# A change to a kernel

A Trainium2 kernel in raw Bass. Each change is traced through the code before it is run; then its result is given, and at the end why.

## The inputs

From the reference program:

~~~python
kernel_name = 'mk_seq_postln_d2_jaxref_r8_9afc93'
~~~

The reference program's inputs, by name, type and shape:

~~~text
L0_attn_hidden_states: float32 [4, 512, 256]
L0_attn_w_qkv: float32 [256, 768]
L0_attn_b_qkv: float32 [768]
L0_attn_w_out: float32 [256, 256]
L0_attn_b_out: float32 [256]
L0_ffn_amp_w: float32 [256, 256]
L0_ffn_amp_b: float32 [256]
L0_ffn_ph_w: float32 [256, 256]
L0_ffn_ph_b: float32 [256]
L0_ffn_ent_w: float32 [2, 256, 1024]
L0_ffn_ent_b: float32 [2, 1024]
L0_ffn_ent_pw: float32 [2, 1024, 256]
L0_ffn_ent_pb: float32 [2, 256]
L0_ffn_path_w: float32 [2, 2, 256, 256]
L0_ffn_path_b: float32 [2, 2, 256]
L0_ffn_phase: float32 [2, 2, 256]
L0_ffn_ln3_g: float32 [2, 256]
L0_ffn_ln3_b: float32 [2, 256]
L0_ffn_ln4_g: float32 [2, 256]
L0_ffn_ln4_b: float32 [2, 256]
L1_attn_cos: float32 [512, 16]
L1_attn_sin: float32 [512, 16]
L1_attn_Wq: float32 [256, 256]
L1_attn_Wk: float32 [256, 256]
L1_attn_Wv: float32 [256, 256]
L1_attn_Wo: float32 [256, 256]
L1_ffn_W1: float32 [6, 1024, 256]
L1_ffn_B1: float32 [6, 1024]
L1_ffn_W2: float32 [6, 256, 1024]
L1_ffn_B2: float32 [6, 256]
L1_ffn_LN_G: float32 [5, 256]
L1_ffn_LN_B: float32 [5, 256]
~~~

## The kernel

This version passes the check below. Parts that the changes do not touch are left out, as marked.

~~~python
from contextlib import ExitStack
import math
import numpy as np
import concourse.bass as bass
from concourse import mybir
ALU = mybir.AluOpType
ACT = mybir.ActivationFunctionType
F32 = mybir.dt.float32
F32R = mybir.dt.float32r
I32 = mybir.dt.int32
P = 128
B, S, D = 4, 512, 256
RT = S // P
KC = D // P
NT = B * RT
H, DH = 16, 16
PAIRS = H // 2
SLOT = 64
# ... lines 19 to 23 left out
FC = HID // P
# ... lines 25 to 31 left out
B_COL = G_COL + (BLOCKS - 1) * KC
# ... lines 33 to 130 left out
def put(nc, name, offset, column, shape, dt=F32, partitions=P):
    return nc.alloc_sbuf_tensor_at(name, [partitions, *shape], dt, offset=offset + 4 * column).ap()
def sems(stack, nc, names, of=""):
    return {n: stack.enter_context(nc.semaphore(of + n)) for n in names.split()}
def build(nc, A, out):
    g = Shared()
    top = ExitStack()
    with top:
        g.ps = top.enter_context(nc.psum_tensor("ps", [P, 8, 512], F32))
# ... lines 140 to 160 left out
        g.half = g.x_b.rearrange("p (b n) d -> p b (n d)", b=B).rearrange("p b (c s) -> p b c s", c=KC)
# ... lines 162 to 175 left out
        g.wave = sems(top, nc, "v_warm a_trig v_turns v_h a_hh v_gated g_zero v_c p_lin v_mv g_scale g_chain a_norm p_T a_th v_tl a_l1 v_l1 v_chain "
                      "v_scale v_mean a_root v_center g_eps", "wave_")
        g.second = sems(top, nc, "blocks_in b2_in g_ones p_unit a_exp a_v v_unit p_kv v_bd p_num v_att v_z p_attT a_atth v_attl "
                        "p_proj v_sum g_whole g_xa x3_out0 x3_out1 p_T a_xh v_xl a_w1 v_w1", "second_")
        g.feed = sems(top, nc, "p_T a_T v_T a_w v_w p_hid a_g v_gl p_out v_sum v_norm g_mul g_res g_bb "
# ... lines 181 to 194 left out
        g.small = place(top, nc, "small", 20 * D - 80)
# ... lines 196 to 231 left out
    for p, r, kind, arg in WORK_AT:
        if kind in PREVIOUS:
# ... lines 234 to 238 left out
    for p, r, kind, arg in {"first": FIRST_AT, "loop": (), "last": LAST_AT}[when]:
# ... lines 240 to 255 left out
class Uses:
    def __init__(self, before, per_entry, after):
        self.before, self.after = before, after
        self.lists = {when: per_entry(when) for when in ("first", "loop", "last")}
    def number(self, i, when, key):
        if when == "before":
            return self.before.index(key) + 1
        if when == "first":
            return len(self.before) + self.lists["first"].index(key) + 1
        start = len(self.before) + len(self.lists["first"])
        if when == "after":
            return start + (B - 2) * len(self.lists["loop"]) + len(self.lists["last"]) + self.after.index(key) + 1
        return (i - 1) * len(self.lists["loop"]) + start + self.lists[when].index(key) + 1
WORK = Uses([], lambda when: list(work_table(when).values()), [])
EXCHANGE = Uses([("neg", 0)], exchange_list, [("group", -1)])
def attention0(nc, A, g, top):
    ps, ident, ident_r, xn = g.ps, g.ident, g.ident_r, g.xn
    x_in, x_res = g.hs[:, 0, :, :], g.hs[:, 1, :, :]
    GROUPS = H // 4
    UH = H // 2
    UC = 3 * D // 2
    UP = UH // 2
    COLS = [S - P * i for i in range(RT)]
# ... lines 279 to 285 stand in the diff
    wqkv_l = put(nc, "wqkv_l", g.early, 6 * D, [KC, 3 * D], F32R)
    x_h = put(nc, "x_h", g.early, 12 * D, [KC, S], F32R)
    x_l = put(nc, "x_l", g.early, 16 * D, [KC, S], F32R)
    raw_path = put(nc, "raw_path", g.early, 0, [4, KC, D])
    raw_gate = put(nc, "raw_gate", g.early, 8 * D, [KC, 2 * D])
# ... lines 291 to 295 left out
    qkv = put(nc, "qkv", g.heads, 0, [RT, UC])
    q_stack = put(nc, "q_stack", g.heads, 6 * D, [UH, SLOT], F32R)
    k_stack = put(nc, "k_stack", g.keys, 0, [UH, SLOT], F32R)
    heads_T = g.heads_T
    wout_h = put(nc, "wout_h", g.small, HALF, [KC, D], F32R)
    wout_l = put(nc, "wout_l", g.small, HALF + 512, [KC, D], F32R)
    q_mask = put(nc, "q_mask", g.small, 1040, [S])
# ... lines 303 to 308 stand in the diff
    mod, ent_pb = g.x_a[:, 12:16, :], g.x_a[:, 8:10, :]
    ent_t = ([g.w2_raw[:, m, :] for m in range(MC0)],
             [(g.xn[:, 1, :, :], g.hs[:, 0, :, :])[m // 4][:, m % 4, :] for m in range(MC0)])
    raw_pw = (g.w1_raw[:, :, :].rearrange("p c (m d) -> p (c m) d", d=D), raw_pw1)
    raw_l1 = g.w2_raw[:, :, :].rearrange("p (n c) d -> p n c d", c=KC)
    mod_dram = nc.dram_tensor("wave_mod", (4 * D,), F32, kind="Internal").ap()
    out_T = put(nc, "out_T", g.small, 2864, [S])
    neg_max = put(nc, "neg_max", g.small, 3376, [P], F32R)
    top_score = g.top_score
    neg_rows = put(nc, "neg_rows", g.small, 3504, [2, P], F32R, 2 * RT)
    inv = put(nc, "inv", g.small, 0, [RT, 4])
    att = put(nc, "att", g.small, 3760, [RT, D])
    spare = att_h[:, :, :].rearrange("p a d -> p (a d)")
    stacks = ((q_stack, k_stack),
              (spare[:, 0:UH * SLOT].rearrange("p (h n) -> p h n", n=SLOT),
               spare[:, UH * SLOT:2 * UH * SLOT].rearrange("p (h n) -> p h n", n=SLOT)))
# ... lines 325 to 329 left out
    work, outputs, exchange = ps[:, 5, :], ps[:, 6, :], ps[:, 7, :]
    block = g.block = top.enter_context(nc.Block())
    def tile_number(i, half, t):
        return RT * (2 * i + half) + t
    def entries(eng, entry):
        entry(0, "first")
# ... lines 336 to 341 left out
        at = SG_COL + (st - 1) * KC + c
        return g.bias_col[:, at:at + 1]
    HEADS_DONE = WORK.number(B - 2, "loop", ("project", (3, RT - 1))) if B > 2 else 0
    def wait(eng, sem, count):
        if not isinstance(count, int) or count > 0:
            eng.wait_ge(sem, count)
    @block.sync
    def _(sp):
# ... lines 350 to 365 left out
        for name, at, n in (("L0_ffn_amp_b", 0, 2), ("L0_ffn_ph_b", 2, 2)):
            sp.dma_start(bias_rows[at:at + n, :],
                         A[name].rearrange("(c p) -> c p", p=P)).then_inc(s["small_in"], 16)
        for name, at, n in (("L0_ffn_ent_b", 4, 2 * MC0), ("L1_ffn_B1", 20, BLOCKS * FC),
                            ("L1_ffn_LN_G", G_COL, (BLOCKS - 1) * KC), ("L1_ffn_LN_B", B_COL, (BLOCKS - 1) * KC)):
# ... lines 371 to 386 left out
        def max_row(i, when, pair):
            sp.wait_ge(s["ex_read"], EXCHANGE.number(i, when, ("neg", pair)) + 1)
            p = pair % PAIRS
            for o in range(2):
                row = o * SLOT + 3 * DH
                sp.dma_start(heads_T[row:row + 1, p // UP, 0, p % UP, :].bitcast(F32).rearrange("o (t c) -> o t c", t=RT),
                             neg_rows[o * RT:(o + 1) * RT, p % 2, :].bitcast(F32)
                             ).then_inc(s[f"m_row{p % 2}"], 16)
        def entry(i, when):
# ... lines 396 to 398 left out
            for p in range(PAIRS):
                if p < PAIRS - 1 or when != "last":
                    max_row(i, when, p + 1)
                if p == 4 and when != "first":
                    sp.wait_ge(s["work_read"], WORK.number(i, when, ("out", 1)) + 1)
                    sp.dma_start(x_res, x_dram[:, i, :, :]).then_inc(s["xres_in"], 16)
                if p == 5 and when == "last":
                    sp.wait_ge(s["p_work"], WORK.number(i, when, ("entangle", (0, 1))))
                    for n, name in enumerate(("L1_attn_Wq", "L1_attn_Wk", "L1_attn_Wv", "L1_attn_Wo")):
                        sp.dma_start(raw_l1[:, n, :, :], A[name + "_T"].rearrange("(c p) n -> p c n", p=P)
                                     ).then_inc(s["l1_in"], 16)
        max_row(-1, "before", 0)
# ... lines 411 to 416 stand in the diff
        def heads_of(t):
            return qkv[:, t, :].rearrange("p (h c d) -> p h c d", h=UH, c=3)
        def rotate(i, when, half, t):
            n = tile_number(i, half, t)
            if when == "before":
                pool.wait_ge(s["first_v"], n + 1)
            else:
                pool.wait_ge(s["work_read"], WORK.number(i, when, ("project", (half, t))) + 1)
            wait(pool, s["g_rope"], n)
# ... lines 426 to 434 left out
            pool.tensor_tensor(r, by_cos, by_sin, ALU.add).then_inc(s["g_rope"], 1)
        def values(half, t):
            u = half % 2
            pool.tensor_copy(val[:, t, u * UH:(u + 1) * UH, 0:DH], heads_of(t)[:, :, 2, :]
                             ).then_inc(s["g_val"], 1)
        def select(i, p, r):
            pool.wait_ge(s["a_exp"], 2 * ((i * PAIRS + p) * RT + r + 1))
            diagonal = probs[:, p % 2, :, OFF[J_ORDER[r]]:OFF[J_ORDER[r]] + P]
            pool.affine_select(diagonal, diagonal, [[0, 2], [1, P]], ALU.is_ge, 0.0, base=0,
                               channel_multiplier=-1).then_inc(s["g_sel"], 1)
        def stack_low(i, half, t):
            pool.wait_ge(s["a_stack"], tile_number(i, half, t) + 1)
# ... lines 447 to 449 left out
            pool.tensor_tensor(k_stack[:, :, 2 * DH:3 * DH], heads[:, :, 1, :],
                            k_stack[:, :, 0:DH].bitcast(F32), ALU.subtract).then_inc(s["stack_low"], 1)
        def keep(b, t, last=False):
            if t == 0:
                if last:
                    pool.wait_ge(s["work_read"], WORK.number(B - 1, "last", ("offset", 2)) + 1)
                pool.wait_ge(s["v_norm"], b + 2)
# ... lines 457 to 459 left out
            if t == RT - 1:
                ins.then_inc(s["g_x1"], 1)
# ... lines 462 to 467 left out
        def entry(i, when):
            table = work_table(when)
            for p in range(PAIRS):
                for r in range(RT):
# ... lines 472 to 477 left out
                    for half, t in VALUES_AT.get((p, r), ()):
                        if of_entry(when, half):
                            if t == 0:
                                wait(pool, s["p_out"], i * GROUPS + (half - 1) * GROUPS // 2)
# ... lines 482 to 489 left out
        for t in range(RT):
            if t == 2:
                pool.wait_ge(s["wsplit_h"], 3)
                pool.tensor_tensor(wout_l[:, :, :], raw_out, wout_h[:, :, :].bitcast(F32),
                                   ALU.subtract).then_inc(s["g_wout"], 1)
# ... lines 495 to 503 left out
    def _(act):
# ... lines 505 to 508 left out
        def weights_high(u):
            cols = slice(u * UC, (u + 1) * UC)
            act.wait_ge(s[f"qkv_in{u}"], 16)
            act.activation(wqkv_h[:, :, cols], raw_qkv[:, :, cols], ACT.Copy).then_inc(s["wsplit_h"], 1)
        def high(i, when, kind, arg):
            act.wait_ge(s["p_work"], WORK.number(i, when, (kind, arg)))
            if kind == "x_T":
                act.activation(x_h[:, arg, :], work, ACT.Copy).then_inc(s["a_xT"], 1)
            elif kind == "att_T":
                act.activation(att_h[:, arg, :], work, ACT.Copy).then_inc(s["a_attT"], 1)
            else:
                act.activation(g.xT_h[:, i - 1, arg, :], work, ACT.Copy).then_inc(s["a_nT"], 1)
        def stack_high(i, half, t, pair=stacks[0]):
            q_s, k_s = pair
            act.wait_ge(s["g_rope"], tile_number(i, half, t) + 1)
            heads = qkv[:, t, :].rearrange("p (h c d) -> p h c d", h=UH, c=3)
            act.activation(q_s.rearrange("p h (n d) -> p h n d", d=DH)[:, :, 0:3:2, :],
                           bcast(heads[:, :, 0, :], 2, [P, UH, 2, DH]), ACT.Copy)
            act.activation(k_s.rearrange("p h (n d) -> p h n d", d=DH)[:, :, 0:2, :],
                           bcast(heads[:, :, 1, :], 2, [P, UH, 2, DH]), ACT.Copy).then_inc(s["a_stack"], 1)
        def copy_k(i, when, half, t):
            u = half % 2
            act.wait_ge(s["p_work"], WORK.number(i, when, ("stack", (half, t))))
            act.activation(heads_T[:, u, 1, :, t * P:(t + 1) * P],
                           work.rearrange("p (b c) -> p b c", c=P), ACT.Copy).then_inc(s["work_read"], 1)
        def copy_q(i, when, half, t):
            u = half % 2
# ... lines 536 to 541 stand in the diff
                act.wait_ge(s["p_score"], ((i * PAIRS + p) * RT + r) * 2 + o + 1)
                act.activation(probs[:, p % 2, o, OFF[j]:OFF[j] + COLS[j]],
                               ps[:, score_bank(r, o), 0:COLS[j]], ACT.Exp).then_inc(s["a_exp"], 1)
        def matrix_high(st):
            src = raw_path[:, MATRIX_AT[st], :, :]
            act.wait_ge(s["v_matrix"], MATRIX_NUMBER[st])
            if st == 0:
                ins = act.activation(g.stage_w_h[:, st, :, :], src, ACT.Copy)
            else:
                for c in range(KC):
                    ins = act.activation(g.stage_w_h[:, st, c, :], src[:, c, :], ACT.Copy, scale=row_gain(st, c))
            ins.then_inc(s["a_split"], 1)
        def gate_weights_high():
            act.wait_ge(s["gate_in"], 32)
            act.wait_ge(s["stack_low"], tile_number(B - 1, 1, RT - 1) + 1)
            act.wait_ge(s["g_val"], 2 * RT * B)
            act.activation(g.gate_h, raw_gate, ACT.Copy).then_inc(s["a_gate_h"], 1)
# ... lines 559 to 566 left out
        def copy_outputs(i, when, q, use):
            act.wait_ge(s["p_out"], i * GROUPS + q + 1)
            act.wait_ge(s["p_ex"], EXCHANGE.number(i, when, use))
            act.activation(out_T[:, :], outputs, ACT.Copy).then_inc(s["a_out"], 1)
        def entry(i, when):
            table = work_table(when)
            for p in range(PAIRS):
                for r in range(RT):
                    exponentials(i, p, r)
                    if when == "last" and p * RT + r < len(raw_loads):
                        act.wait_ge(s["p_work"], HEADS_DONE)
                        dst, src, name = raw_loads[p * RT + r]
                        act.dma_start(dst, src).then_inc(s[name], 16)
                    if r == 2 and p % 2 == 0 and (p or when != "first"):
                        copy_outputs(i, when, p // 2 - 1, ("neg", p + 1))
                    kind, arg = table.get((p, r), (None, None))
                    if kind == "stack":
                        copy_k(i, when, *arg)
# ... lines 585 to 590 stand in the diff
                        gate_weights_high()
                    if when == "last" and (p, r) in MATRIX_HIGH_AT:
                        matrix_high(MATRIX_HIGH_AT[p, r])
        def first_copies(t):
            act.wait_ge(s["first_s"], t + 1)
            for n, bank in zip((1, 0), first_banks[t]):
                act.activation(heads_T[:, 0, n, :, t * P:(t + 1) * P], ps[:, bank, :].rearrange("p (b c) -> p b c", c=P),
                               ACT.Copy).then_inc(s["first_copied"], 1)
        weights_high(0)
        for c in range(KC):
            act.wait_ge(s["first_T"], c + 1)
            act.activation(x_h[:, c, :], ps[:, c, :], ACT.Copy).then_inc(s["a_xT"], 1)
# ... lines 603 to 605 left out
        act.activation(wave_phase[:, 3, :], wave_phase[:, 1, :], ACT.Sin).then_inc(s["a_sin"], 1)
        act.wait_ge(s["mask_v"], 1)
        for t in range(RT):
            if t >= 2:
                act.wait_ge(s["first_s"], t - 1)
# ... lines 611 to 616 stand in the diff
        stack_high(-1, 3, 0)
        act.activation(wave_phase[:, 2, 0:1], wave_phase[:, 3, 0:1], ACT.Exp)
        act.wait_ge(s["g_wout"], 1)
        entries(act, entry)
        copy_outputs(B - 1, "last", GROUPS - 1, ("group", GROUPS - 2))
        for n in range(4):
            gate_function(act, g, n)
        for c in range(KC):
            act.wait_ge(s["p_tail"], c + 1)
            act.activation(att_h[:, c, :], ps[:, c, :], ACT.Copy).then_inc(s["a_attT"], 1)
# ... lines 627 to 631 left out
        for n in range(2):
            ins = act.activation(g.stage_c_hl[:, n:STAGES:2, :], g.stage_c[:, 1 - n:STAGES:2, :], ACT.Copy)
        ins.then_inc(s["a_c"], 1)
        for c in range(KC):
            act.wait_ge(s["p_tail"], 5 + c)
            act.activation(g.xT_h[:, B - 1, c, :], ps[:, 2 + c, :], ACT.Copy).then_inc(s["a_nT"], 1)
# ... lines 638 to 640 left out
    def _(pe):
        def max_pass(i, p, t, unit_at):
            if p % UP == 0:
                if unit_at[1] == "before":
                    pe.wait_ge(s["first_copied"], 2 * (t + 1))
                else:
                    key = ("stack", (1 if p else 2, t))
                    pe.wait_ge(s["work_read"], WORK.number(*unit_at, key) + 1)
                    pe.wait_ge(s["ex_read"], EXCHANGE.number(*unit_at, key) + 1)
            for o in range(2):
                n = (i * PAIRS + p) * 2 * RT + 2 * t + o
                rows = slice(o * SLOT, (o + 1) * SLOT)
                pe.wait_ge(s["v_max"], n + 1)
                pe.matmul(ps[:, o, 0:(t + 1) * P], heads_T[rows, p // UP, 0, p % UP, t * P:(t + 1) * P],
                          heads_T[rows, p // UP, 1, p % UP, 0:(t + 1) * P], start=True, stop=True).then_inc(s["p_max"], 1)
        def score_pass(i, p, r):
# ... lines 657 to 659 left out
            wait(pe, s["a_exp"], ((i * PAIRS + p) * RT + r) * 2 - (0 if r == 0 else 1))
            for o in range(2):
                rows = slice(o * SLOT, (o + 1) * SLOT)
                pe.matmul(ps[:, score_bank(r, o), 0:COLS[j]], heads_T[rows, p // UP, 1, p % UP, j * P:(j + 1) * P],
                          heads_T[rows, p // UP, 0, p % UP, j * P:S], start=True, stop=True).then_inc(s["p_score"], 1)
        def value_pass(i, q, r):
            j = J_ORDER[r]
            if r == 0:
                pe.wait_ge(s["a_out"], i * GROUPS + q + 1)
                if q % 2 == 0:
                    pe.wait_ge(s["g_val"], 2 * RT * i + (q // 2 + 1) * RT)
            pe.wait_ge(s["g_sel"], (i * PAIRS + 2 * q + 1) * RT + r + 1)
# ... lines 672 to 676 left out
            if r == RT - 1:
                mm.then_inc(s["p_out"], 1)
        def max_rows(i, when, p, pair):
            pe.wait_ge(s["v_neg"], pair + 3)
            pe.wait_ge(s["ex_read"], EXCHANGE.number(i, when, ("neg", p)))
            pe.transpose(exchange[:, 0:P].bitcast(F32R), neg_max[:, :], ident_r[:, :]).then_inc(s["p_ex"], 1)
        def transpose_outputs(i, when, q):
            pe.wait_ge(s["a_out"], i * GROUPS + q + 2)
            pe.wait_ge(s["ex_read"], EXCHANGE.number(i, when, ("group", q if when != "after" else -1)))
# ... lines 686 to 697 stand in the diff
            for p in range(UP):
                mm = pe.transpose(bank[:, p * P:(p + 1) * P].bitcast(F32R),
                                  heads[:, 2 * p:2 * p + 2, :].rearrange("p a b -> p (a b)"), ident_r[:, :])
            return mm
        def project_out(bank, half):
            for t in (2 * half, 2 * half + 1):
                n = 0
                for c in range(KC):
                    for x, w in ((att_h, wout_h), (att_h, wout_l), (att_l, wout_h)):
                        mm = pe.matmul(bank[:, (t % 2) * D:(t % 2 + 1) * D],
                                       x[:, c, t * P:(t + 1) * P], w[:, c, :], start=(n == 0), stop=(n == 5))
                        n += 1
            return mm
        def use_work(i, when, kind, arg):
            if (kind, arg) == ("stack", (1, 1)) and when != "last":
                pe.wait_ge(s["ex_read"], EXCHANGE.number(i, when, (kind, arg)))
# ... lines 714 to 720 stand in the diff
            elif kind == "out":
                mm = project_out(work, arg)
            elif kind == "bias":
                pe.wait_ge(s["small_in"], 96 + 16 * 2 * (STAGES - 1))
                mm = pe.transpose(work[:, 0:BIAS_COLS], bias_rows[:, :], ident[0:BIAS_COLS, 0:BIAS_COLS])
            elif kind in ("entangle", "constant"):
                l = arg[0] if kind == "entangle" else arg
# ... lines 728 to 733 left out
                for m in range(MC0):
                    col = 4 + l * MC0 + m
                    if kind == "entangle":
# ... lines 737 to 739 left out
                    mm = pe.matmul(work[:, 0:D], lhsT, raw_pw[l][:, m, :], start=(m == 0), stop=(m == MC0 - 1))
            elif kind == "offset":
                pe.wait_ge(s["v_matrix"], MATRIX_NUMBER[arg])
                for c in range(KC):
                    col = SB_COL + (arg - 1) * KC + c
                    mm = pe.matmul(work[:, 0:D], g.bias_col[:, col:col + 1].broadcast_to([P, P]),
                                   raw_path[:, MATRIX_AT[arg], c, :], start=(c == 0), stop=(c == KC - 1))
            else:
# ... lines 748 to 750 left out
                elif kind == "att_T":
                    pe.wait_ge(s["ex_read"], EXCHANGE.number(i, when, ("group", -1)) + 1)
                    src = att
                else:
                    pe.wait_ge(s["v_norm"], i + 1)
# ... lines 756 to 758 left out
            mm.then_inc(s["p_work"], 1)
            if kind == "stack":
                pe.wait_ge(s["ex_read"], EXCHANGE.number(i, when, (kind, arg)))
# ... lines 762 to 766 left out
        def entry(i, when):
            table = work_table(when)
            for p in range(PAIRS):
                for r in range(RT):
# ... lines 771 to 791 left out
                    if (p, r) in KEEP_AT[when]:
                        count, use = KEEP_AT[when][p, r]
                        wait(pe, s["work_read"], WORK.number(i, when, use))
                        keep_busy(work, count)
        def first_project(half, t, bank):
            project(ps[:, bank, :], half, t).then_inc(s["first_p"], 1)
        def first_stack(t):
            pe.wait_ge(s["stack_low"], t + 1)
# ... lines 800 to 832 left out
        pe.wait_ge(s["first_v"], 2)
        first_stack(1)
        first_project(3, 1, 7)
        pe.wait_ge(s["first_v"], 4)
# ... lines 837 to 847 left out
        for t in range(RT):
            keep_busy(outputs, (4, 3, 2, 2)[t])
            max_pass(0, 1, t, (-1, "before"))
            if t == 0:
                pe.wait_ge(s["first_v"], 8)
# ... lines 853 to 865 left out
        pe.wait_ge(s["work_read"], WORK.number(B - 1, "last", ("next_T", KC - 1)) + 1)
        pe.wait_ge(s["a_exp"], 2 * B * PAIRS * RT)
# ... lines 868 to 873 left out
        pe.wait_ge(s["ex_read"], EXCHANGE.number(B, "after", ("group", -1)) + 1)
# ... lines 875 to 879 left out
        for half in range(2):
# ... lines 881 to 883 left out
        pe.wait_ge(s["v_norm"], B + 1)
# ... lines 885 to 888 left out
    def _(v):
# ... lines 890 to 892 left out
        v.sem_inc(s["v_max"], 2)
        v.sem_inc(s["v_neg"], 2)
# ... lines 895 to 907 left out
        def maximum(i, p, t):
            if t == 0:
                v.wait_ge(s["v_neg"], i * PAIRS + p + 1)
            for o in range(2):
                v.wait_ge(s["p_max"], (i * PAIRS + p) * 2 * RT + 2 * t + o + 1)
                v.tensor_tensor_reduce(
                    ps[:, o, 0:(t + 1) * P], ps[:, o, 0:(t + 1) * P], q_mask[:, S - (t + 1) * P:S],
                    1.0, MASKED, ALU.add, ALU.max,
                    top_score[:, p % 2, o * RT + t:o * RT + t + 1]).then_inc(s["v_max"], 1)
        def negate(i, p):
            v.wait_ge(s["v_max"], (i * PAIRS + p + 1) * 2 * RT + 2)
            v.tensor_scalar(neg_max[:, 0:2 * RT], top_score[:, p % 2, :], -1.0, None,
                            ALU.mult).then_inc(s["v_neg"], 1)
        def take_rows(i, when, key, pair, half):
            v.wait_ge(s["p_ex"], EXCHANGE.number(i, when, ("neg", key)))
            wait(v, s[f"m_row{pair}"], 32 * half)
            v.tensor_copy(neg_rows[:, pair, :], ps[0:2 * RT, 7, 0:P]).then_inc(s["ex_read"], 1)
        def take_outputs(i, when, q):
            v.wait_ge(s["p_ex"], EXCHANGE.number(i, when, ("group", q if when != "after" else -1)))
# ... lines 927 to 933 left out
        def low(i, when, kind, c):
# ... lines 935 to 938 left out
            elif kind == "att_T":
                high, dst = att_h[:, c, :], att_l[:, c, :]
            else:
                high, dst = g.xT_h[:, b, c, :], g.xT_l[:, b, c, :]
            v.tensor_tensor(dst, work, high.bitcast(F32), ALU.subtract).then_inc(s["work_read"], 1)
            if kind == "x_T" and c == KC - 1:
# ... lines 945 to 958 stand in the diff
                l, c = arg
                chain.settle()
                v.tensor_copy(raw_path[:, 2 * l + 1, c, :], work[:, 0:D]).then_inc(s["work_read"], 1)
                if c:
                    v.wait_ge(s["work_read"], WORK.number(i, when, (kind, arg)) + 1)
                    add_identity(2 * l + 1)
            elif kind == "constant":
                chain.settle()
                v.wait_ge(s["wave_rows_in"], 32)
                v.tensor_tensor(g.stage_c[:, 2 * arg + 1, :], work[:, 0:D], ent_pb[:, arg, :], ALU.add
                                ).then_inc(s["work_read"], 1)
            elif kind == "offset":
                chain.settle()
                at = MATRIX_AT[arg]
                if arg == 2:
                    v.wait_ge(s["work_read"], WORK.number(i, when, ("constant", 1)) + 1)
                v.tensor_tensor(g.stage_c[:, at, :], g.stage_c[:, at, :], work[:, 0:D], ALU.add
                                ).then_inc(s["work_read"], 1)
            else:
                v.wait_ge(s["g_res"], i)
                v.wait_ge(s["v_norm"], i)
                v.tensor_tensor(g.rsum[:, 2 * arg:2 * arg + 2, :], work.rearrange("p (b c) -> p b c", c=D),
                                x_res[:, 2 * arg:2 * arg + 2, :], ALU.add).then_inc(s["work_read"], 1)
        def add_identity(n):
            for c in range(KC):
                ins = v.tensor_tensor(raw_path[:, n, c, c * P:(c + 1) * P], raw_path[:, n, c, c * P:(c + 1) * P],
                                      ident[:, :], ALU.add)
# ... lines 986 to 997 left out
        def prepare():
# ... lines 999 to 1017 left out
            v.wait_ge(s["work_read"], WORK.number(B - 1, "last", ("stack", (1, RT - 1))) + 1)
            v.wait_ge(s["ex_read"], EXCHANGE.number(B - 1, "last", ("stack", (1, RT - 1))) + 1)
            v.tensor_tensor(g.gate_l, raw_gate, g.gate_h.bitcast(F32), ALU.subtract).then_inc(s["v_gate_l"], 1)
# ... lines 1021 to 1032 left out
        def normalise(i, when):
            if when == "after":
                v.wait_ge(s["v_tail"], 2 * KC)
            else:
                v.wait_ge(s["work_read"], WORK.number(i, when, ("out", 1)) + 1)
            yield from layernorm_steps(v, chain, g.lnw, g.rsum, xn[:, 0, :, :], s["v_norm"],
                                       (s["g_x1"], i))
        PREPARE_AT = ((1, 2), (1, 3), (2, 0), (2, 1), (2, 2), (2, 3), (3, 2), (3, 3), (4, 0), (5, 1), (5, 3), (6, 1),
                      (6, 3))
        def entry(i, when):
# ... lines 1043 to 1046 left out
            for n, (p, r) in enumerate(slots):
# ... lines 1048 to 1056 left out
                elif when != "last":
                    maximum(i + 1, p + 2 - PAIRS, r)
                if row_next and p != 5:
                    take_rows(i, when, p + 1, (p + 1) % 2, i * (PAIRS // 2) + (p + 1) // 2)
                if turned and (p, r) not in LOW_FIRST:
                    low(i, when, kind, arg)
# ... lines 1063 to 1069 stand in the diff
                if r == RT - 1:
                    if p + 2 < PAIRS:
                        negate(i, p + 2)
                    elif when != "last":
                        negate(i + 1, p + 2 - PAIRS)
                if (p, r) == (4, 0) and when != "first":
# ... lines 1076 to 1079 left out
        def weights_low(u):
            cols = slice(u * UC, (u + 1) * UC)
            v.wait_ge(s["wsplit_h"], u + 1)
            v.tensor_tensor(wqkv_l[:, :, cols], raw_qkv[:, :, cols], wqkv_h[:, :, cols].bitcast(F32),
                            ALU.subtract).then_inc(s["wsplit_l"], 1)
        def first_add(half, t, bank):
            n = tile_number(-1, half, t)
            u = half % 2
            v.wait_ge(s["first_p"], n + 1)
            if half == 3:
                v.wait_ge(s["stack_low"], t + 1)
                v.wait_ge(s["g_val"], t + 1)
            v.tensor_tensor(qkv[:, t, :], ps[:, bank, 0:UC], b_qkv[:, u * UC:(u + 1) * UC], ALU.add
                            ).then_inc(s["first_v"], 1)
        def first_low(t):
            v.wait_ge(s["a_stack"], t + 1)
            heads = qkv[:, t, :].rearrange("p (h c d) -> p h c d", h=UH, c=3)
            q_s, k_s = stacks[t % 2]
            v.tensor_tensor(q_s[:, :, DH:2 * DH], heads[:, :, 0, :], q_s[:, :, 0:DH].bitcast(F32), ALU.subtract)
            v.tensor_tensor(k_s[:, :, 2 * DH:3 * DH], heads[:, :, 1, :], k_s[:, :, 0:DH].bitcast(F32),
                            ALU.subtract).then_inc(s["stack_low"], 1)
# ... lines 1101 to 1111 left out
        before = phase
# ... lines 1113 to 1124 left out
        chain.step(v.scalar_tensor_tensor(turn, turn, -2.0, sin_full, ALU.mult, ALU.add))
        chain.settle()
        v.tensor_scalar(turn, turn, 1.0, None, ALU.add).then_inc(s["v_mod"], 1)
# ... lines 1128 to 1141 left out
        maximum(0, 0, 3)
        negate(0, 0)
        for t in range(RT):
            maximum(0, 1, t)
# ... lines 1146 to 1151 stand in the diff
            v.wait_ge(s["a_attT"], KC * (B - 1) + c + 1)
            v.tensor_tensor(att_l[:, c, :], ps[:, c, :], att_h[:, c, :].bitcast(F32), ALU.subtract
                            ).then_inc(s["v_tail"], 1)
        v.wait_ge(s["g_res"], B)
        v.wait_ge(s["v_norm"], B)
        for half in range(2):
            v.wait_ge(s["p_tail"], KC + half + 1)
            v.tensor_tensor(g.rsum[:, 2 * half:2 * half + 2, :], ps[:, 2 + half, :].rearrange("p (b c) -> p b c", c=D),
                            x_res[:, 2 * half:2 * half + 2, :], ALU.add).then_inc(s["v_tail"], 1)
# ... lines 1161 to 1163 left out
        for c in range(KC):
            v.wait_ge(s["a_nT"], KC * (B - 1) + c + 1)
            v.tensor_tensor(g.xT_l[:, B - 1, c, :], ps[:, 2 + c, :], g.xT_h[:, B - 1, c, :].bitcast(F32), ALU.subtract
# ... lines 1167 to 1169 left out
        for n in range(2):
            rows = g.stage_c_hl[32:64, n:STAGES:2, :]
            ins = v.tensor_tensor(rows, g.stage_c[32:64, 1 - n:STAGES:2, :], rows.bitcast(F32), ALU.subtract)
# ... lines 1173 to 1175 left out
def gate_product(pe, g, n):
    b, w, m = n // 4, n // 2 % 2, n % 2
    if n >= 4:
        pe.wait_ge(g.first["a_gate"], n - 3)
# ... lines 1180 to 1185 left out
    mm.then_inc(g.first["p_gate"], 1)
def gate_function(act, g, n):
    b, w, m = n // 4, n // 2 % 2, n % 2
    act.wait_ge(g.first["p_gate"], n + 1)
    act.activation((g.amp, g.tanh)[w][:, b, m, :], gate_bank(g, n), (ACT.Sigmoid, ACT.Tanh)[w],
                   bias=g.bias_col[:, 2 * w + m:2 * w + m + 1]).then_inc(g.first["a_gate"], 1)
def first_sine(act, g, b):
    act.wait_ge(g.first["a_gate"], 4 * (b + 1))
# ... lines 1194 to 1209 left out
def gated_high(act, g, b):
    act.wait_ge(g.wave["v_h"], b + 1)
    act.activation(g.xT_h[:, b, :, :], g.amp[:, b, :, :], ACT.Copy).then_inc(g.wave["a_hh"], 1)
# ... lines 1213 to 1216 left out
def rest(nc, A, g, out):
    ps, ident, xn, hs, block = g.ps, g.ident, g.xn, g.hs, g.block
    first, wave, second, feed = g.first, g.wave, g.second, g.feed
    amp, tanh, half = g.amp, g.tanh, g.half
# ... lines 1221 to 1287 left out
    def number(*key):
        return NORMS.index(key) + 1
    def normalised(eng, *key):
        if key in WHOLE:
            eng.wait_ge(second["g_whole"], WHOLE.index(key) + 1)
        else:
            eng.wait_ge(wave["a_norm"], number(*key))
# ... lines 1295 to 1332 left out
    def _(sp):
        sp.wait_ge(first["p_work"], WORK.number(B - 1, "last", ("constant", 1)))
# ... lines 1335 to 1370 left out
        for b in range(B - 1):
            if b < B - 2:
                sp.wait_ge(feed["v_norm"], turn_of(LAST, b))
# ... lines 1374 to 1382 left out
    def _(pool):
        pool.wait_ge(first["p_work"], WORK.number(B - 1, "last", ("constant", 1)))
        pool.memset(sel.bitcast(F32), 0.0).then_inc(wave["g_zero"], 1)
        pool.wait_ge(wave["g_zero"], 1)
        for row in (0, 32):
            pool.memset(sel[row:row + 1, :].bitcast(F32), 1.0).then_inc(wave["g_zero"], 1)
# ... lines 1389 to 1391 left out
        pool.wait_ge(first["p_gate"], 4 * B)
# ... lines 1393 to 1439 left out
        for i in range(0, LAST):
            for b in range(B):
                rows = slice(b * RT, (b + 1) * RT)
                pool.wait_ge(feed["v_norm"], turn_of(i, b))
# ... lines 1444 to 1446 left out
                pool.tensor_tensor(g.x_a[:, rows, :], g.x_a[:, rows, :],
                                   bcast(g.mlp_b[:, i, :], 1, [P, RT, D]), ALU.add).then_inc(feed["g_res"], 1)
        for b in range(B):
# ... lines 1450 to 1452 left out
            pool.tensor_tensor(g.x_a[:, rows, :], g.x_a[:, rows, :], kept(b), ALU.add).then_inc(feed["g_x3"], 1)
    @block.tensor
    def _(pe):
# ... lines 1456 to 1468 left out
        def turn(st, b):
            pe.wait_ge(wave["a_norm"], number("stage", st, b))
# ... lines 1471 to 1486 left out
        def unit(b, at):
# ... lines 1488 to 1493 left out
            if n >= 3:
                pe.wait_ge(second["a_exp"], n - 2)
# ... lines 1496 to 1547 left out
        def project(b):
            pe.wait_ge(second["v_attl"], KC * (b + 1))
            for t in range(RT):
                n = 0
                for c in range(KC):
                    for x, w in ((att_h, g.wo_h), (att_h, g.wo_l), (att_l, g.wo_h)):
                        mm = pe.matmul(ps[:, 5 + t // 2, (t % 2) * D:(t % 2 + 1) * D],
                                       x[:, c, t * P:(t + 1) * P], w[:, c, :], start=(n == 0), stop=(n == 5))
                        n += 1
            mm.then_inc(second["p_proj"], 1)
# ... lines 1558 to 1566 left out
        def transposes(i, b):
# ... lines 1568 to 1572 left out
            else:
                src, at = xn[:, b % 2, :, :], KC * turn_of(i, b)
                pe.wait_ge(feed["v_norm"], turn_of(i, b))
# ... lines 1576 to 1582 left out
        def hidden(i, b, tiles=range(FC)):
            early = i == 0
            for f in tiles:
# ... lines 1586 to 1594 left out
                if early and n < 3:
                    pe.wait_ge(second["a_exp"], B * UNITS - 2 + n)
# ... lines 1597 to 1610 left out
        def output(i, b):
# ... lines 1612 to 1626 left out
            mm.then_inc(feed["p_out"], 1)
# ... lines 1628 to 1653 left out
        pe.wait_ge(first["v_tail"], 3 * KC)
# ... lines 1655 to 1658 left out
        pe.wait_ge(first["v_split"], STAGES)
# ... lines 1660 to 1665 left out
        pe.wait_ge(first["a_gate"], 4 * B)
# ... lines 1667 to 1681 left out
        for at in range(UNITS):
# ... lines 1683 to 1719 left out
        for at in range(2, UNITS):
# ... lines 1721 to 1743 left out
    def _(act):
        def normalise(st, b):
            scale, shift = factors(act, "stage", st, b)
            for k in range(RT):
                ins = act.activation(normed(b)[:, k, :], banks(b)[k], ACT.Identity,
                                     bias=shift[:, k:k + 1], scale=scale[:, k:k + 1])
            ins.then_inc(wave["a_norm"], 1)
        def high(st, b):
            for c in range(KC):
                act.wait_ge(wave["p_T"], st * 2 * B + 2 * b + c + 1)
                act.activation(g.xT_h[:, b, c, :], ps[:, 2 * b + c, :], ACT.Copy).then_inc(wave["a_th"], 1)
        def attention_weight_high(n):
            if n == 0:
                act.wait_ge(first["l1_in"], 64)
            act.activation(attention_weights()[0][n], raw_l1[:, n, :, :], ACT.Copy).then_inc(wave["a_l1"], 1)
        def output_high(b, c):
            act.wait_ge(wave["p_T"], wave_done(b, c))
            act.activation(g.xT_h[:, b, c, :], ps[:, turn_bank(b, c), :], ACT.Copy).then_inc(wave["a_th"], 1)
        def root(*key):
# ... lines 1763 to 1768 left out
            act.activation(logs, means[:, n % 4, :, 1], ACT.Ln, bias=eps).then_inc(wave["a_root"], 1)
            act.wait_ge(wave["a_root"], 2 * n + 1)
            act.activation(roots[:, n % 4, :], logs, ACT.Exp, scale=-0.5).then_inc(wave["a_root"], 1)
        def unit(b, at):
# ... lines 1773 to 1779 left out
            act.activation(pos[:, n % 2, 0:width], ps[:, n % 3, 0:width], ACT.Relu).then_inc(second["a_exp"], 1)
            if j >= KC:
# ... lines 1782 to 1785 left out
                act.activation(v1[:, b % 2, j - KC, :, 0:P],
                               ps[:, n % 3, D:2 * D].rearrange("p (m n) -> p m n", m=KC),
                               ACT.Copy).then_inc(second["a_v"], 1)
        def attention_high(b):
            for c in range(KC):
# ... lines 1791 to 1793 left out
                act.activation(att_h[:, c, :], ps[:, 5 + c, :], ACT.Copy).then_inc(second["a_atth"], 1)
        def next_high(b, c):
            act.wait_ge(second["p_T"], KC * b + c + 1)
            act.activation(g.xT_h[:, b, c, :], ps[:, 7, :], ACT.Copy).then_inc(second["a_xh"], 1)
        def weight_high(i, w):
            if w == 0:
                act.wait_ge(w2_in, (i + 2) * 16)
                if i:
                    act.wait_ge(feed["p_out"], i * B)
# ... lines 1803 to 1806 left out
            act.activation(piece(w, w1_h, w2_h), raw_piece(w), ACT.Copy).then_inc(feed["a_w"], 1)
        def high_next(i, b):
            for c in range(KC):
                if i is None:
                    act.wait_ge(feed["p_T"], c + 1)
                    act.activation(g.xT_h[:, b, c, :], ps[:, 6 + c, :], ACT.Copy).then_inc(feed["a_T"], 1)
# ... lines 1813 to 1815 left out
                offset = g.bias_col[:, B_COL + i * KC + c:B_COL + i * KC + c + 1]
# ... lines 1817 to 1824 left out
        def gelu(i, b, f):
            n = b * FC + f
            bias = g.bias_col[:, 4 + 2 * MC0 + i * FC + f:4 + 2 * MC0 + i * FC + f + 1]
# ... lines 1828 to 1832 left out
            if f == 0 and (turn_of(i, b) > 2):
                act.wait_ge(feed["p_out"], turn_of(i, b) - 2)
            bank = ps[:, hidden_bank(i, n), :]
            act.activation(G32[n % 4], bank, ACT.Gelu, bias=bias)
            act.activation(G_h[b % 2][f], bank, ACT.Gelu, bias=bias).then_inc(feed["a_g"], 1)
# ... lines 1838 to 1916 left out
        for c in range(KC):
            act.activation(w1_h[:, c, :], g.w1_raw[:, c, :], ACT.Copy).then_inc(second["a_w1"], 1)
# ... lines 1919 to 1925 left out
        for at in range(3, UNITS):
# ... lines 1927 to 1958 left out
        chain, tiles = Chain(v, wave["v_chain"]), Chain(v, feed["v_tile"])
# ... lines 1960 to 2294 left out
        for at in range(2, UNITS):
# ... lines 2296 to 2339 left out
        elif name not in UNUSED:
# ... lines 2341 to 2368 left out
~~~

## The check

Each version is built for the chip and then run in the instruction-level simulator with its race detector on. The run must end, and the outputs must be finite and agree with the reference within bounds. A version can fail by a data race, a semaphore race, a deadlock, NaN or inf, wrong values, a read of memory that it has not written, or a refusal by the build. The simulator fills memory that was never written with NaN and refuses most reads of bytes that still belong to an earlier tile.

## Change 1, to the kernel above

~~~diff
--- before.py
+++ after.py
@@ -279,7 +279,7 @@
     OFF = [sum(COLS[:i]) for i in range(RT)]
     s = g.first = sems(top, nc, "ident_in rope_in const_in first_T first_p first_v first_s first_copied qkv_in0 qkv_in1 out_in wsplit_h wsplit_l g_wout const_v mask_v x_in xres_in g_res g_ones "
              "p_work work_read p_ex ex_read a_xT a_attT a_nT v_xT g_rope g_chain g_val a_stack stack_low "
-             "p_max v_max v_neg m_row0 m_row1 p_score a_exp g_sel p_out a_out v_chain v_norm g_x1 "
+             "g_one a_bias v_bias_low p_max v_max v_neg m_row0 m_row1 p_score a_exp g_sel p_out a_out v_chain v_norm g_x1 "
              "phase_in v_turn a_sin v_mod mod_out mod_in small_in wave_rows_in path_in gate_in ent_in l1_in last_in "
              "v_bias v_matrix a_split v_split a_gate_h v_gate_l p_gate a_gate p_tail v_tail a_c")
     wqkv_h = put(nc, "wqkv_h", g.early, 0, [KC, 3 * D], F32R)
@@ -303,6 +303,9 @@
     rope = put(nc, "rope", g.rope_place, 0, [2, RT, 4])
     b_qkv = put(nc, "b_qkv", g.small, 1552, [3 * D])
     b_out = put(nc, "b_out", g.small, 2320, [D])
+    b_rows = put(nc, "b_rows", g.small, 1552, [3 * D], F32R)
+    b_spare = put(nc, "b_spare", g.small, 3760, [3 * D], F32R)
+    one_rows = put(nc, "one_rows", g.small, 3504, [P], F32R)
     turned = put(nc, "turned", g.small, 2576, [2, 2 * UH * 4])
     wave_phase = put(nc, "wave_phase", g.small, 2704, [4, 4 * D // P])
     bias_rows = put(nc, "bias_rows", g.small, 2736, [P], F32, BIAS_COLS)
@@ -411,6 +414,10 @@
         entries(sp, entry)
     @block.gpsimd
     def _(pool):
+        pool.memset(one_rows[SLOT:P, :].bitcast(F32), 0.0).then_inc(s["g_one"], 1)
+        pool.wait_ge(s["g_one"], 1)
+        for row in (SLOT, SLOT + 32):
+            pool.memset(one_rows[row:row + 1, :].bitcast(F32), 1.0).then_inc(s["g_one"], 1)
         pool.memset(val[:, :, :, DH:2 * DH], 1.0).then_inc(s["g_ones"], 1)
         pool.wait_ge(s["rope_in"], 32)
         chain = Chain(pool, s["g_chain"])
@@ -536,6 +543,12 @@
             act.wait_ge(s["p_ex"], EXCHANGE.number(i, when, ("stack", (half, t))))
             act.activation(heads_T[:, u, 0, :, t * P:(t + 1) * P],
                            exchange.rearrange("p (b c) -> p b c", c=P), ACT.Copy).then_inc(s["ex_read"], 1)
+        def copy_heads(i, when, half, t):
+            n = tile_number(i, half, t)
+            act.wait_ge(s["p_work"], WORK.number(i, when, ("project", (half, t))))
+            wait(act, s["stack_low"], n - RT + 1)
+            wait(act, s["g_val"], n - RT + 1)
+            act.activation(qkv[:, t, :], work[:, 0:UC], ACT.Copy).then_inc(s["work_read"], 1)
         def exponentials(i, p, r):
             j = J_ORDER[r]
             for o in range(2):
@@ -585,6 +598,8 @@
                         copy_q(i, when, *arg)
                     elif kind in ("x_T", "att_T", "next_T"):
                         high(i, when, kind, arg)
+                    elif kind == "project":
+                        copy_heads(i, when, *arg)
                     if (p, r) in HIGH_AT and of_entry(when, HIGH_AT[p, r][0]):
                         stack_high(i, *HIGH_AT[p, r])
                     if when == "last" and (p, r) == (2, 3):
@@ -611,6 +626,8 @@
             stack_high(-1, 2, t, stacks[t % 2])
             if t:
                 first_copies(t - 1)
+        act.wait_ge(s["first_v"], 2 * RT)
+        act.activation(b_spare[SLOT:P, :], b_qkv[SLOT:P, :], ACT.Copy).then_inc(s["a_bias"], 1)
         act.wait_ge(s["out_in"], 16)
         act.activation(wout_h[:, :, :], raw_out, ACT.Copy).then_inc(s["wsplit_h"], 1)
         first_copies(RT - 1)
@@ -686,12 +703,12 @@
             for t in range(RT):
                 mm = pe.transpose(exchange[:, t * P:(t + 1) * P], out_T[:, t * P:(t + 1) * P], ident[:, :])
             mm.then_inc(s["p_ex"], 1)
-        def project(bank, half, t):
+        def project(bank, half, t, stop=True):
             u, n = half % 2, 0
             for c in range(KC):
                 for x, w in ((x_h, wqkv_h), (x_h, wqkv_l), (x_l, wqkv_h)):
                     mm = pe.matmul(bank[:, 0:UC], x[:, c, t * P:(t + 1) * P],
-                                   w[:, c, u * UC:(u + 1) * UC], start=(n == 0), stop=(n == 5))
+                                   w[:, c, u * UC:(u + 1) * UC], start=(n == 0), stop=(stop and n == 5))
                     n += 1
             return mm
         def turn_stack(bank, heads):
@@ -714,7 +731,13 @@
                 keep_busy(exchange, 3)
             wait(pe, s["work_read"], WORK.number(i, when, (kind, arg)))
             if kind == "project":
-                mm = project(work, *arg)
+                if (i, when) == (0, "first") and arg == (2, 0):
+                    pe.wait_ge(s["g_one"], 3)
+                    pe.wait_ge(s["v_bias_low"], 1)
+                project(work, *arg, stop=False)
+                u = arg[0] % 2
+                mm = pe.matmul(work[:, 0:UC], one_rows[SLOT:P, :], b_rows[SLOT:P, u * UC:(u + 1) * UC],
+                               start=False, stop=True)
             elif kind == "stack":
                 pe.wait_ge(s["stack_low"], tile_number(i, *arg) + 1)
                 mm = turn_stack(work, k_stack)
@@ -945,14 +968,7 @@
                 v.sem_inc(s["v_xT"], 1)
         def take_work(i, when, kind, arg):
             v.wait_ge(s["p_work"], WORK.number(i, when, (kind, arg)))
-            if kind == "project":
-                half, t = arg
-                u, n = half % 2, tile_number(i, half, t)
-                wait(v, s["stack_low"], n - RT + 1)
-                wait(v, s["g_val"], n - RT + 1)
-                v.tensor_tensor(qkv[:, t, :], work[:, 0:UC], b_qkv[:, u * UC:(u + 1) * UC], ALU.add
-                                ).then_inc(s["work_read"], 1)
-            elif kind == "bias":
+            if kind == "bias":
                 v.tensor_copy(g.bias_col[:, :], work[:, 0:BIAS_COLS]).then_inc(s["work_read"], 1)
                 v.sem_inc(s["v_bias"], 1)
             elif kind == "entangle":
@@ -1063,7 +1079,7 @@
                 kind, arg = table.get((p, r), (None, None))
                 if when == "last" and (p, r) in PREPARE_AT:
                     next(work_ahead)
-                if kind in ("project", "out", "bias", "entangle", "constant", "offset"):
+                if kind in ("out", "bias", "entangle", "constant", "offset"):
                     take_work(i, when, kind, arg)
                 if group_at(p, r, when):
                     take_outputs(i, when, p // 2 - 1)
@@ -1146,6 +1162,9 @@
             if t == 0:
                 take_rows(-1, "before", 0, 0, 0)
         negate(0, 1)
+        v.wait_ge(s["a_bias"], 1)
+        v.tensor_tensor(b_rows[SLOT + 32:P, :], b_qkv[SLOT + 32:P, :], b_spare[SLOT + 32:P, :].bitcast(F32), ALU.subtract)
+        v.tensor_copy(b_rows[SLOT:SLOT + 32, :], b_spare[SLOT:SLOT + 32, :].bitcast(F32)).then_inc(s["v_bias_low"], 1)
         entries(v, entry)
         take_outputs(B - 1, "after", GROUPS - 1)
         for c in range(KC):
~~~

### Trace

1. The diff, hunk by hunk.
- Adds semaphores `g_one`, `a_bias`, `v_bias_low`.
- Adds views in `g.small`: `b_rows` (columns 1552 to 2319, over `b_qkv`), `b_spare` (3760 to 4527, over `att`), `one_rows` (3504 to 3631, over `neg_rows`).
- Pool: three memsets of `one_rows`, each incrementing `g_one`.
- ACT: new `copy_heads`, `work` (bank 5) to `qkv[:, t, :]`, incrementing `work_read`.
- ACT `entry`: calls it for `"project"`.
- ACT prologue: waits `first_v >= 8`, copies `b_qkv[64:128]` to `b_spare`, increments `a_bias`.
- PE `project`: gains a `stop` argument.
- PE `use_work`: a seventh matmul `one_rows[64:128]` by `b_rows[64:128]`, with two waits at `(0, "first")`, `(2, 0)`.
- DVE: the `"project"` branch and its call go; two new prologue instructions write `b_rows` and increment `v_bias_low`.

2. Shapes and operands. UH = 8, UC = 384, SLOT = 64. Both operands of the bias matmul start at partition 64, with K = 64, M = 128, N = 384; 384 fp32 fit in one bank. The Trainium skill page "TensorE: Matmul & The Clock Gate" requires the tile's row to match the operands' start partition at 0/32/64/96, and 64 does. The new DVE subtract reads both SBUF inputs from partition 96, so they share a quadrant. ACT reading PSUM and writing SBUF is legal. The views add no space: 4528 is below `20 * D - 80` = 5040.

3. The bias arithmetic. Partitions 64 to 95 of `b_rows` receive the rounded part from `b_spare`; partitions 96 to 127 receive `b_qkv` minus that part. `one_rows` is 1.0 on rows 64 and 96 and 0.0 on the other rows from 64 to 127, so the matmul adds high plus low, which is the bias. The group keeps `start=(n == 0)` on its first matmul and the seventh has `start=False`, so it adds. The load of `b_qkv` is left out; the old add read all 128 partitions, so rows 64 to 127 are written.

4. Does `one_rows` collide with `neg_rows`? `neg_rows` is declared with `2 * RT` = 8 partitions, and `take_rows` writes `neg_rows[:, pair, :]` from `ps[0:2 * RT, 7, 0:P]`. The memsets and the matmul use partitions 64 to 127. The bytes are disjoint. On the pool, `wait_ge(s["g_one"], 1)` separates the zero fill from the ones. Only one increment is pending at that wait. The PE's `g_one >= 3` needs all three increments.

5. Are the old readers of `b_qkv` done before DVE overwrites it? `first_add` runs for halves 2 and 3 at i = -1: n = 4(-2 + 2) + t = 0 to 3, then 4 to 7, giving eight increments of `first_v`. ACT waits for `first_v >= 8`, copies, increments `a_bias`; DVE waits `a_bias >= 1` before writing. So the eight reads and ACT's read precede both writes. The two DVE writes cover different partitions and the subtract is in place element by element.

6. Is `att` written while `b_spare` is in use? The body of `take_outputs`, which feeds the `att_T` transposes, is left out, but it is called on DVE inside `entries`, after the two new reads. It waits on `p_ex` for a group, which the PE raises later in program order than... the position of the `v_bias_low` wait, provided `(2, 0)` comes first; the work table is left out, so that link is not established here.

7. Does the PE see both halves of `b_rows`? The two lines are `v.tensor_tensor(b_rows[SLOT + 32:P, :], ...)` with no increment, then `v.tensor_copy(b_rows[SLOT:SLOT + 32, :], ...).then_inc(s["v_bias_low"], 1)`. The Trainium skill page "PSUM — Partial Sum Buffer" calls the VectorE queue strict FIFO and says an engine-attached update fires on that instruction's completion. The reader is the PE behind that semaphore, not the next DVE instruction, so the stale same-engine read hazard does not arise. The increment sits on the last of the pair, which covers rows 96 to 127 as well.

8. Which project runs first? The prologue handles tiles 0 to 7 with i = -1, halves 2 and 3, which are batch 0. In entry i the stack keys in `max_pass` are `(1 if p else 2, t)`. For i = 0, half 1 gives n = 4 + t, the numbers already taken by (-1, 3, t); half 2 gives 8 + t. So the first project of entry 0 is `(2, 0)`, n = 8, and the guard waits there. Next come (2, 1) to (2, 3), then n = 12 + t, reached either as (0, 3, t) or (1, 1, t). Later projects follow on the PE in program order after that wait. `first_project` keeps `stop=True` and its bias still comes from `first_add`.

9. The removed DVE branch carried three waits: `p_work`, `stack_low >= n - 3` and `g_val >= n - 3`. `copy_heads` repeats all three. For n = 8 they are 5 and 5: `stack_low` for tile 4 and the value copy of tile 4, both readers of `qkv[:, 0, :]`. For n = 19: 16 and 16. For the last tile, n = 31: 28 and 28. The other readers of the old tile are the rotation on the pool, which `stack_high` waits for by `g_rope`, and `stack_high`, which `stack_low` waits for by `a_stack`. Both therefore precede the `stack_low` count. The visible `stack_low` increment is on its last pool instruction.

10. Does `work_read` stay in order? It still gains one increment per use. Use k's reader waits `p_work >= k`; the PE waits `work_read >= k` before use k, which by the `+ 1` in consumers such as `rotate` means use k-1 has been read. Only one reader can thus be pending at any time, and moving it from DVE to ACT leaves each count unambiguous. `rotate` waits for number + 1, now raised by ACT's copy.

11. What did DVE gain implicitly from the old write of `qkv`? DVE's reads of `qkv` are in `first_low`, prologue only, and increment `stack_low` for tiles 0 to 3, below the count 5. For PSUM: while ACT reads bank 5, the PE is held off `work` by `work_read`. `keep_busy(work, count)` waits `work_read >= number(use)`, which counts the same uses as before. DVE's other readers of `work` wait on their own `p_work` number in `take_work`, and in `low` on the count that ACT's `high` raises after its own `p_work` wait for that use.

12. Can ACT block in a cycle? In slot (p, r) ACT issues `exponentials`, then `copy_heads`, then `stack_high`. `copy_heads` for n needs `a_stack` for tile n - 4, from ACT's own earlier `stack_high`. `HIGH_AT` and `VALUES_AT` are left out. Tile n - 4 belongs to the previous half, whose stack use needs `stack_low` before the PE turns it. In the prologue ACT's wait for `first_v >= 8` comes before `first_copies(3)`; `first_add(3, 3)` needs `stack_low >= 4`, from `first_low(3)` after `stack_high(-1, 2, 3)`, already issued. The PE's project of (3, 3) is in left-out lines; its `max_pass(0, 1, 0)` followed by `first_v >= 8` needs only `first_copied >= 2`. DVE's wait on `a_bias` comes after `negate(0, 1)`, and ACT reaches the copy without needing anything later from DVE. No printed line closes a cycle.

13. Weighing. No printed line shows a certain fault. The open points rest on unseen tables: a cycle through the new `first_v` wait or `copy_heads`, and the reuse of `att` after `b_spare`. The riskiest new access is ACT's write of `qkv[:, t, :]` over a tile still read by pool and ACT, closed by `wait(act, s["stack_low"], n - RT + 1)` and `wait(act, s["g_val"], n - RT + 1)`. The version should pass; a deadlock or data race is the next most likely result.

Verdict before the run: it passes the check (chance of passing: 62 in 100).

### Result

The version failed with a data race.

~~~text
RaceCondition: Serialization hazard (Pool instruction with Q7 core 0 writing SBUF partitions 64-79 then Pool instruction with Q7 core 4 writing SBUF partitions 64-79): the earlier instruction is Pool instruction #6 and engine Pool is only synchronized with Pool instructions through #5 when the current instruction issues; two Q7 cores both reading, or both writing, the same 16 SBUF partitions at the same time can corrupt data and hang the Pool engine (seen on trn2 hardware). Make the Pool engine wait for the earlier instruction's completion before it issues the current one.
Earlier instruction:
I-252 :  PL Memset wait:S[g_one]>=1 out=[dt.float32@one_rows_93_set+8192:[[128, 1], [1, 128]]] mode=Const constant=1065353216  update:S[g_one]++1
Current instruction:
I-254 :  PL Memset out=[dt.float32@val_78_set+16:[[2048, 128], [32, 64], [1, 16]]] mode=Const constant=1065353216  update:S[g_ones]++1
~~~

## Trying a fix

The message pairs Pool instruction #6, `I-252`, with `I-254`. Offset 8192 is 64 * 128, so `I-252` sets row `SLOT` of `one_rows` to 1.0; `I-254` fills `val`. Q7 cores are counted from the operand's start partition: core 0 serves partitions 64-79 for `I-252`, core 4 for `I-254`. The change put its memsets before the `val` fill, and its only wait, `g_one >= 1`, covers the zero fill, #5. Distinct addresses do not remove this hazard. The row 96 memset has the same slip: core 0 against core 6 on partitions 96-111. A repair must let all three increments arrive before `val` is filled. A wait for `g_one >= 3` there covers both rows; moving the `val` fill first would still need a wait.

~~~diff
--- before.py
+++ after.py
@@ -419,4 +419,5 @@
         for row in (SLOT, SLOT + 32):
             pool.memset(one_rows[row:row + 1, :].bitcast(F32), 1.0).then_inc(s["g_one"], 1)
+        pool.wait_ge(s["g_one"], 3)
         pool.memset(val[:, :, :, DH:2 * DH], 1.0).then_inc(s["g_ones"], 1)
         pool.wait_ge(s["rope_in"], 32)
~~~

Three memsets raise `g_one` by one each, and all are issued before the new wait, so a count of 3 is reachable and means every one has completed. Both row memsets then precede the `val` fill and all later Pool work. No space changes. The remaining risk is a fault hidden behind this early stop: a cycle through `first_v` or `copy_heads`, or reuse of the bytes of `b_rows` or `b_spare` in left-out lines. Chance of passing: 77 in 100.

The patched version passed the check.

The run confirms that the wait for all three increments clears the reported hazard, and that no second fault stops this check; the patched version was not run on a chip. The wait cures the fault. The try's "must" is too strict: with the `val` fill first, a wait for that fill before the memsets would also keep these pairs apart. The patch's wait gives up the overlap of the row memsets with the `val` fill and keeps the change whole. The row 96 pair follows from the same rule, but no run tested it alone.

## Why change 1 failed

The deciding rule comes from the message: two Q7 cores must not both write, or both read, one group of 16 partitions at once, which it says can corrupt data and hang the Pool engine, as seen on trn2 hardware. The Trainium skill page "GPSIMD Engine Reference" says that consecutive Pool instructions are no barrier between cores. Before the change the `val` memset was the first Pool instruction of its block, so no such write stood before it there.

The trace in hindsight. Step 4 visited these memsets and stopped at "The bytes are disjoint" and "`wait_ge(s["g_one"], 1)` separates the zero fill from the ones". Both are true, but the first compares `one_rows` only with `neg_rows`, and the step never looked at the next Pool instruction, which the hunk prints directly after the loop. One-partition writes starting at 64 and 96 beside a full-width write called for the question of which core serves each.

Step 2 checked operands for PE, DVE and ACT and skipped Pool, and step 13 ranked the write of `qkv[:, t, :]` as the riskiest access. Its "No printed line shows a certain fault" was wrong, since the diff prints both instructions of the hazard, and its list of open points left that hazard out.

Step 12 is false where it says that `max_pass(0, 1, 0)` needs only `first_copied >= 2`. With `p` = 1 the test `p % UP == 0` fails, so it does not wait on `first_copied` itself. It waits for `v_max >= 9` and then `v_max >= 10`, counts that DVE reaches in `maximum(0, 0, 3)`. That step waits for the matmuls of pass (0, 0, 3). The call of that pass is left out; if it is made with `"before"`, as the printed calls are, it waits for `first_copied >= 8`, and so for `first_copies(3)`, which ACT issues after its new wait. The passing run shows that no deadlock follows.

To carry over. When a change adds Pool compute instructions, compare the start partitions of their operands with those of the Pool compute instructions before and after them that touch the same 16-partition group and that no completion wait separates from them. By the checker's message, where different cores both write that group, or both read it, they need a completion wait between them even when the bytes are disjoint.
